# A change to a kernel

A Trainium2 kernel in raw Bass. Each change is traced through the code before it is run; then its result is given, and at the end why.

## The inputs

From the reference program:

~~~python
kernel_name = 'mk_xattn_ffn_d1_seqx_r4_61b588'
~~~

The reference program's inputs, by name, type and shape:

~~~text
x: float32 [4, 1024, 256]
ctx_1024: float32 [4, 77, 256]
fside_Bx16_0: float32 [4, 16]
L0_xattn_ln1_w: float32 [256]
L0_xattn_ln1_b: float32 [256]
L0_xattn_ln2_w: float32 [256]
L0_xattn_ln2_b: float32 [256]
L0_xattn_Wq: float32 [256, 1024]
L0_xattn_Wkv: float32 [256, 2048]
L0_xattn_Wout: float32 [1024, 256]
L0_ffn_Wr: float32 [256, 9]
L0_ffn_Wg: float32 [9, 256, 704]
L0_ffn_Wu: float32 [9, 256, 704]
L0_ffn_Wd: float32 [9, 704, 256]
~~~

## The kernel

This version passes the check below. Parts that the changes do not touch are left out, as marked.

~~~python
import math
from contextlib import ExitStack
import concourse.bass as bass
from concourse import mybir
F32 = mybir.dt.float32
F32R = mybir.dt.float32r
F16 = mybir.dt.float16
I32 = mybir.dt.int32
U32 = mybir.dt.uint32
ALU = mybir.AluOpType
ACT = mybir.ActivationFunctionType
AX_X = mybir.AxisListType.X
P = 128
B, S, D = 4, 1024, 256
M, H, DH = 77, 16, 64
INNER = H * DH
E, FI = 9, 704
KT = D // P
# ... lines 19 to 21 left out
EX = E + 1
HKE = HK + EX
DE = D + EX
KC = (HK + P - 1) // P
KLAST = HK - (KC - 1) * P
PAIRS = H // 2
BM = B * M
CR = (BM + P - 1) // P
# ... lines 30 to 35 left out
KV_PIECES = [slice(n * INNER + i * INNER // 2, n * INNER + (i + 1) * INNER // 2) for i in range(2) for n in range(2)]
X_PARTS = [(0, TB), (TB, TB + 6), (TB + 6, 2 * TB), (2 * TB, 3 * TB), (3 * TB, T)]
WQ_PARTS = [(0, PAIRS // 2), (PAIRS // 2, PAIRS)]
CONST_AT = (3, 5)
ACT_HEADS = 2
POOL_HEADS = [(2, 5), (5, PAIRS)]
STATS_DONE = 4
VALS_FROM = 4
# ... lines 44 to 50 stand in the diff
PT_GROUPS = [(c, min(c + 4, KC)) for c in range(0, KC, 4)]
NG = len(PT_GROUPS)
W = 256
WB = W // P
REGION = B * S + W
# ... lines 56 to 68 left out
FC = (FI + P - 1) // P
# ... lines 70 to 85 left out
NT = len(TILES)
# ... lines 87 to 98 left out
def program(nc, x, ctx_rows, fside, ln1_w, ln1_b, ln2, wq, wkv, wout, wr, wg, wu, wd, wout_turned, out):
    valmat_dram = nc.dram_tensor("valmat_dram", (B, H, M, DE), F32).ap()
    expert_in = nc.dram_tensor("expert_in", (ROWS, ROW), F32).ap()
    with ExitStack() as ctx:
        def sem(name):
            return ctx.enter_context(nc.semaphore(name))
        def sb(name, shape, dt=F32, on=ctx):
            return on.enter_context(nc.sbuf_tensor(name, shape, dt))
        banks = ctx.enter_context(nc.psum_tensor("banks", [P, 8, 512], F32))
        bank = [banks[:, i, :] for i in range(8)]
# ... lines 109 to 117 left out
        wout_sb = xs[:, wout_from:].rearrange("p (c n) -> p c n", c=PAIRS)
# ... lines 119 to 123 left out
        ones = sb("ones", [P, P])
        before = sb("before", [P, P], F16)
# ... lines 126 to 139 left out
        wr_sb = sb("wr_sb", [P, KT, EX])
        wr_sum = sb("wr_sum", [P, EX])
# ... lines 142 to 184 left out
        wkv_hi = sb("wkv_hi", [P, KT, 2 * INNER], F32R, prep)
        wkv_lo = sb("wkv_lo", [P, KT, 2 * INNER], F32R, prep)
# ... lines 187 to 189 left out
        c_t = sb("c_t", [P, KT, BM], F32, prep)
        wout_t = sb("wout_t", [P, KT, INNER], F32, prep)
# ... lines 192 to 205 left out
        c_parts = [sb(f"c_{n}", [P, KT, BM], F32R, early) for n in ("hi", "lo")]
        ln_cols = sb("ln_cols", [P, 2, KT], F32, early)
# ... lines 208 to 281 left out
        def turned_tokens(t):
            blocks = TILES[t][0]
            return bank[5 - t % 2][:, 0:KT * blocks * P].rearrange("p (k n) -> p k n", k=KT)
        def tokens_t(t, part):
            return tok_t[t % 2][part][:, :, 0:TILES[t][0] * P]
        def turned_hid(t):
            return (unit_banks(t, 1)[:, 1, :].rearrange("p (c n) -> p c n", n=P), bank[5 - t % 2][:, KT * P:KT * P + P],
                    bank[5 - t % 2][0:FHALF, KT * P + P:KT * P + 2 * P])
        def product(to, a, b, first, last):
            nc.tensor.matmul(to, a[0], b[0], start=first, stop=False)
            nc.tensor.matmul(to, a[0], b[1], start=False, stop=False)
            return nc.tensor.matmul(to, a[1], b[0], start=False, stop=last)
        x_loaded = [sem(f"x_loaded{i}") for i in range(len(X_PARTS))]
        ctx_loaded = sem("ctx_loaded")
# ... lines 296 to 307 stand in the diff
        wq_loaded = sem("wq_loaded")
        wout_loaded = sem("wout_loaded")
        wout_turned_loaded = sem("wout_turned_loaded")
        wr_cols_hi = sem("wr_cols_hi")
        wr_cols_split = sem("wr_cols_split")
# ... lines 313 to 330 left out
        prep_made = sem("prep_made")
        prep_moved = sem("prep_moved")
        heads_made = sem("heads_made")
        pool_heads_made = sem("pool_heads_made")
        keys_made = sem("keys_made")
        keys_moved = sem("keys_moved")
# ... lines 337 to 408 left out
        pads_zeroed = sem("pads_zeroed")
        gu_done = sem("gu_done")
        silu_done = sem("silu_done")
        hid_ready = sem("hid_ready")
        down_done = sem("down_done")
        res_ready = sem("res_ready")
# ... lines 415 to 420 stand in the diff
        SOON_STORES = STORES // CR * (CR - 1)
        SOON_VALS = SOON_STORES * STORE_PAIRS
        MATS = H * KT
        STATS_AT = 2 * TB
        X_OFF_AT = STATS_AT + 4
# ... lines 426 to 433 left out
            return (wgu_loaded if gate_up else wd_loaded)[pair % WEIGHT_SLOTS], (pair // WEIGHT_SLOTS + 1) * WEIGHT_LOADS
        def gate_up_split(t, u):
            return (early_split, u + 1) if t < EARLY else (weights_split, gate_pieces_to(t + 1))
        def down_split(t):
            return (early_down_split, 2) if t < EARLY else (down_split_made, down_pieces_to(t + 1))
        def tokens_loaded(t):
            return tok_loaded[t % 2], (t // 2 + 1) * 16
        def prep_bank(n):
            return bank[n % 4]
        def mat_bank(m):
            return bank[4 + m % 4 if m < TURN_AT else LAST_BANKS[m - TURN_AT]]
        def keys_for(i):
            return SCORE_BANKS[i][1] * KT
        def val_place(m):
            return m // STORE_PAIRS, m % STORE_PAIRS
        def store_place(n):
            return (n // (CR - 1), n % (CR - 1)) if n < SOON_STORES else (n - SOON_STORES, CR - 1)
# ... lines 451 to 454 left out
        def context_rows(r):
            return min(P, BM - r * P)
# ... lines 457 to 468 left out
        def val_banks(m):
            first = 2 * (m % 2) if m < SOON_VALS else 3 + 3 * (m % 2)
            return banks[:, first:first + 2, 0:DE]
        def late_vals(s):
            return range(SOON_VALS + s * LATE_VALS, min(SOON_VALS + (s + 1) * LATE_VALS, VALS))
        def result_bank(t, a):
            if t == NT - 1 and a:
                return bank[7 - t % 2][:, 0:D]
            return bank[6 + t % 2][:, a * D:(a + 1) * D]
        block = ctx.enter_context(nc.Block())
        @block.sync
        def _(sp):
# ... lines 481 to 483 left out
            sp.dma_start(c_sb[0:BM - whole, CR - 1, :], rows[whole:]).then_inc(ctx_loaded, 16)
# ... lines 485 to 487 left out
            for i, cols in enumerate(KV_PIECES):
# ... lines 489 to 491 left out
            sp.dma_start(wr_sb[:, :, 0:E], wr.rearrange("(k p) e -> p k e", p=P)).then_inc(wr_loaded, 16)
            sp.dma_start(wq_sb[:], wq).then_inc(wq_loaded, 16)
            sp.dma_start(wout_t[:], wout_turned.rearrange("(k p) c -> p k c", p=P)).then_inc(wout_turned_loaded, 16)
            sp.dma_start(wout_sb[:, :, 0:D], wout.rearrange("(c p) n -> p c n", p=P)).then_inc(wout_loaded, 16)
# ... lines 496 to 535 left out
            for i in range(SPARE // W):
                at = E * REGION + i * W
                sp.dma_start(expert_in[at:at + W, :].rearrange("(a p) d -> p a d", p=P), blank[:]).then_inc(spare_stored, 16)
# ... lines 539 to 547 left out
            def load_gate_up(e, to, loaded, needed=None):
                gate, up = (w[bass.ds(e, 1), :, :].rearrange("a (k p) f -> p (a k) f", p=P) for w in (wg, wu))
                to = gate_up_of(to)
                sp.dma_start(to[:, :, 0:FI], gate, cond=needed).then_inc(loaded, 16)
                sp.dma_start(to[:, :, FI:FI + FHALF], up[:, :, FULL:FI], cond=needed).then_inc(loaded, 16)
                sp.dma_start(to[:, :, FI + FHALF:GU], up[:, :, 0:FULL], cond=needed).then_inc(loaded, 16)
            def load_down(e, to, loaded, needed=None):
                rows = wd[bass.ds(e, 1), :, :].rearrange("a f n -> (a f) n")
                to = down_of(to)
                sp.dma_start(to[:, 0:FC - 1, :], rows[0:FULL, :].rearrange("(c p) n -> p c n", p=P), cond=needed).then_inc(loaded, 16)
                for n in range(2):
                    sp.dma_start(to[n * FHALF:(n + 1) * FHALF, FC - 1, :], rows[FULL:FI, :], cond=needed).then_inc(loaded, 16)
# ... lines 560 to 576 left out
            def load_pair_gate_up(pair):
                e, to, needed = pair_place(pair)
                load_gate_up(e, to, wgu_loaded[pair % WEIGHT_SLOTS], needed)
            def load_pair_down(pair):
                e, to, needed = pair_place(pair)
# ... lines 582 to 658 left out
        def _(pool):
            nc.gpsimd.memset(ident[:], 0.0).then_inc(consts_zero, 1)
            nc.gpsimd.memset(ones[:], 1.0).then_inc(consts_zero, 1)
# ... lines 662 to 664 left out
            nc.gpsimd.memset(wr_sb[:, :, E:], 0.0).then_inc(consts_zero, 1)
            nc.gpsimd.memset(euler[:], math.e).then_inc(consts_zero, 1)
            pool.wait_ge(consts_zero, 7)
            nc.gpsimd.affine_select(out=ident[:], in_=ident[:], compare_op=ALU.not_equal, fill=1.0, base=0,
                                    pattern=[[-1, P]], channel_multiplier=1).then_inc(consts_made, 1)
            nc.gpsimd.affine_select(out=before_f, in_=ones[:], compare_op=ALU.is_gt, fill=0.0, base=0,
                                    pattern=[[1, P]], channel_multiplier=-1).then_inc(consts_made, 1)
            for to, step, n in ((expert_ids, 1, E), (region_start, REGION, E), (picks_sum, REGION // P, E), (tile_ids, 1, NP)):
                nc.gpsimd.iota(to[:], pattern=[[step, n]], base=0, channel_multiplier=0,
# ... lines 674 to 678 left out
            for to, first in ((tile_steps, 0), (half_steps, P)):
                nc.gpsimd.iota(to[:], pattern=[[W, MAX_TILES]], base=first, channel_multiplier=0,
                               allow_small_or_imprecise_dtypes=True).then_inc(consts_made, 1)
            for to, first, n in ((token_ids[:], 0, T), (blank[:, :, TOKEN], B * S, WB)):
                nc.gpsimd.iota(to, pattern=[[P, n]], base=first, channel_multiplier=1,
                               allow_small_or_imprecise_dtypes=True).then_inc(blank_made, 1)
            pool.wait_ge(consts_made, 2)
# ... lines 686 to 696 stand in the diff
            pool.wait_ge(ln2_gap_made, 1)
            for c0, c1 in WQ_PARTS:
                nc.gpsimd.tensor_tensor(wq_gap[:, c0:c1, :], wq_sb[:, c0:c1, :],
                                        ln2_rows[:, 1, :].unsqueeze(1).to_broadcast([P, c1 - c0, D]), ALU.mult).then_inc(wq_gap_made, 1)
            pool.wait_ge(wq_gap_made, len(WQ_PARTS))
# ... lines 702 to 707 left out
            for n, (c0, c1) in enumerate(POOL_HEADS):
                for i in range(2):
# ... lines 710 to 712 left out
                    nc.gpsimd.tensor_tensor(wq_head[rows, c0:c1, i, :], wq_sb[rows, c0:c1, :],
                                            wq_const[rows, c0:c1].unsqueeze(2).to_broadcast([DH, c1 - c0, D]), ALU.add
# ... lines 715 to 718 left out
            def x_variance(b):
# ... lines 720 to 723 left out
                nc.gpsimd.tensor_tensor(odd, x_stats[:, own, 4], x_stats[:, own, 1], ALU.subtract).then_inc(x_chain, 1)
                nc.gpsimd.tensor_tensor(var, x_stats[:, own, 2], x_stats[:, own, 5], ALU.add).then_inc(x_chain, 1)
                nc.gpsimd.tensor_tensor(mean, x_stats[:, own, 1], x_stats[:, own, 4], ALU.add).then_inc(x_chain, 1)
# ... lines 727 to 730 left out
                nc.gpsimd.tensor_tensor(var, var, odd, ALU.add).then_inc(x_chain, 1)
            def x_root(b, part):
                cols = slice(b * TB + part * TB // 2, b * TB + (part + 1) * TB // 2)
                done = b * X_CHAIN + 6 + 2 * part
                pool.wait_ge(x_chain, done)
                nc.gpsimd.tensor_scalar(x_var[:, cols], x_var[:, cols], (1.0 + EPS) / 4, EPS * EPS, ALU.mult, ALU.add).then_inc(x_chain, 1)
                pool.wait_ge(x_chain, done + 1)
                nc.gpsimd.tensor_tensor(x_rstd[:, cols], x_var[:, cols], minus_half[:, 0:TB // 2], ALU.pow).then_inc(x_chain, 1)
            def x_offset(b):
# ... lines 740 to 746 left out
                nc.gpsimd.tensor_scalar(off, off, -0.5, 1.0, ALU.mult, ALU.add).then_inc(x_off_made, 1)
                nc.gpsimd.tensor_scalar(mean, mean, 0.5, None, ALU.mult).then_inc(x_chain, 1)
            def x_lacks(b):
                own = slice(b * TB, (b + 1) * TB)
                pool.wait_ge(x_chain, b * X_CHAIN + X_CHAIN)
                nc.gpsimd.tensor_tensor(x_mean[:, own], x_dev[:, own], x_mean[:, own], ALU.subtract).then_inc(x_lack_begun, 1)
                if not b:
                    pool.wait_ge(prep_moved, PREP)
                pool.wait_ge(x_lack_begun, b + 1)
                nc.gpsimd.tensor_tensor(x_lack[:, own, :], x_mean[:, own].unsqueeze(2).to_broadcast([P, TB, E]),
                                        wr_sum[:, 0:E].unsqueeze(1).to_broadcast([P, TB, E]), ALU.mult).then_inc(x_lack_made, 1)
# ... lines 758 to 783 left out
            def gate_sum(t, c):
                pool.wait_ge(gap_exp_done, t + 1)
                nc.gpsimd.tensor_tensor(gate_den[c % 2][:], gap_exp[c % 2][:], ones[:, 0:1], ALU.add).then_inc(gate_den_made, 1)
# ... lines 787 to 793 left out
            def y_root(t):
                pool.wait_ge(y_stats_made, t + 1)
                nc.gpsimd.tensor_tensor(y_var[:], y_mv[:, 1:2], eps[:], ALU.add).then_inc(y_var_made, 1)
# ... lines 797 to 851 left out
            def add_results(t):
                i = t % 2
                for a in range(TILES[t][0]):
                    pool.wait_ge(res_ready, BLOCKS_TO[t] + a + 1)
                    nc.gpsimd.indirect_dma_start(out, bass.IndirectOffsetOnAxis(ap=tok_id[:, t % NOTES, a:a + 1], axis=0),
                                                 res[i][:, a, :], None, compute_op=ALU.add).then_inc(added, 16)
# ... lines 858 to 866 left out
        def _(act):
            def round_kv(pieces):
                for i in pieces:
                    act.wait_ge(wkv_loaded[i], 16)
                    nc.scalar.activation(wkv_hi[:, :, KV_PIECES[i]], wkv_sb[:, :, KV_PIECES[i]], ACT.Copy).then_inc(wkv_hi_made, 1)
            act.wait_ge(consts_zero, 7)
            nc.scalar.activation(wq_head[:].rearrange("p c i n -> p (c i) n"),
# ... lines 874 to 886 stand in the diff
                src = prep_bank(PREP_V + c)
                nc.scalar.activation(v_whole[:, :, c, :], src[:, 0:(CR - 1) * P].rearrange("p (r n) -> p r n", n=P), ACT.Copy)
                nc.scalar.activation(v_last[:, c, :], src[:, (CR - 1) * P:BM], ACT.Copy).then_inc(prep_moved, 1)
            def query_consts(g):
                act.wait_ge(wq_gap_made, g + 1)
                for c in range(*WQ_PARTS[g]):
                    ins = nc.scalar.activation(wq_gap[:, c, :], wq_gap[:, c, :], ACT.Copy, scale=1.0 / D, accum_out=wq_const[:, c:c + 1])
                ins.then_inc(wq_const_made, 1)
            def query_head(c):
# ... lines 896 to 898 left out
                for i in range(2):
                    rows = slice(i * DH, (i + 1) * DH)
                    ins = nc.scalar.activation(wq_head[rows, c, i, :], wq_sb[rows, c, :], ACT.Identity, bias=wq_const[rows, c:c + 1])
                ins.then_inc(heads_made, 1)
            for c in range(PAIRS):
                move_values(c)
                if c in CONST_AT:
                    query_consts(CONST_AT.index(c))
            act.wait_ge(halves_filled, 1)
# ... lines 908 to 915 stand in the diff
            def round_router():
                for k in range(KT):
                    ins = nc.scalar.activation(keymat[0][:, :, k * HKE + HK:(k + 1) * HKE],
                                               wr_sb[:, k, :].unsqueeze(1).to_broadcast([P, B, EX]), ACT.Copy)
                ins.then_inc(wr_cols_hi, 1)
            def val_move(m):
# ... lines 922 to 926 left out
                nc.scalar.activation(staging(n)[0:rows, 2 * c:2 * c + 2, :], val_banks(m)[0:rows], ACT.Copy).then_inc(val_moved[m % 2], 1)
            def normed_plus_one(t, i):
                act.wait_ge(x_off_made, t // TB + 1)
                nc.scalar.activation(zn[i][:], xs[:, t * D:(t + 1) * D], ACT.Identity,
                                     bias=x_off[:, t:t + 1], scale=x_rstd[:, t:t + 1]).then_inc(zn_ready, 1)
            def turn_move(s, c):
                act.wait_ge(turn_done, s + 2)
                nc.scalar.activation(zn_t[(c + 1) % 2][0][:], bank[5][:, 0:KT * P].rearrange("p (k n) -> p k n", n=P),
                                     ACT.Copy).then_inc(turn_moved, 1)
            for m in range(MATS):
                h, k = key_place(m)
                at = k * HKE + h * M
# ... lines 939 to 941 left out
                nc.scalar.activation(keymat[0][:, :, at:at + M], mat_bank(m)[:, 0:BM].rearrange("p (b k) -> p b k", b=B),
                                     ACT.Copy).then_inc(mat_hi, 1)
# ... lines 944 to 951 left out
            def softmax_exp(t, c, i):
                act.wait_ge(row_min_made, t * len(SCORE_BANKS) + i + 1)
                h0, h1 = SCORE_BANKS[i]
                for h in range(h0, h1):
                    ins = nc.scalar.activation(prob[c % 2][:, h * M:(h + 1) * M], bank[i][:, (h - h0) * M:(h - h0 + 1) * M],
                                               ACT.Exp, bias=row_min[c % 2][:, h:h + 1], scale=-1.0,
                                               accum_out=row_sum[c % 2][:, h:h + 1])
                ins.then_inc(exp_done, 1)
            def val_round(b, g):
                act.wait_ge(valmat_loaded, (b + 1) * VAL_LOAD)
                nc.scalar.activation(val_chunk(valmat_hi, b, g), val_chunk(valmat_f, b, g), ACT.Copy).then_inc(valmat_hi_made, 1)
# ... lines 963 to 969 left out
            def step(s, c):
# ... lines 971 to 994 left out
                if has(s, 3) and s - 3 < T - POOL_GAPS:
                    act.wait_ge(gap_ready, s - 2)
                    act.wait_ge(y_rstd_made, s - 2)
                    nc.scalar.activation(gap_exp[(c - 3) % 2][:], gap[(c - 3) % 2][:], ACT.Exp, scale=y_rstd[:]).then_inc(gap_exp_done, 1)
# ... lines 999 to 1004 left out
            def tok_move(t):
                act.wait_ge(tok_turned, t + 1)
                nc.scalar.activation(tokens_t(t, 0), turned_tokens(t), ACT.Copy).then_inc(tok_moved, 1)
# ... lines 1008 to 1012 left out
            def round_pieces(t, u, src):
                act.wait_ge(*weights_loaded(t, True))
                for p0, p1 in PIECES[2 * u:2 * u + 2]:
                    nc.scalar.activation(wgt_hi[half_of(t)][:, p0:p1], src[:, p0:p1], ACT.Copy).then_inc(weights_hi, 1)
            def round_down(t, src):
# ... lines 1018 to 1020 left out
                for p0, p1 in PIECES[2 * KT:]:
                    nc.scalar.activation(wgt_hi[half_of(t)][:, p0:p1], src[:, p0:p1], ACT.Copy).then_inc(down_hi, 1)
# ... lines 1023 to 1029 left out
            def early_down_round():
                act.wait_ge(early_d_loaded, WEIGHT_LOADS)
                for p0, p1 in PIECES[2 * KT:]:
                    nc.scalar.activation(wgt_hi[0][:, p0:p1], spare_wgt[:, p0:p1], ACT.Copy).then_inc(early_hi, 1)
# ... lines 1034 to 1044 left out
            def hid_round(t, u):
                q, i = (UNITS_TO[t] + u) % 2, t % 2
                act.wait_ge(hid_made, UNITS_TO[t] + u + 1)
                if u < UNITS - 1:
                    nc.scalar.activation(hid[i][0][:, 2 * u:2 * u + 2, :], hid_f[q][:], ACT.Copy).then_inc(hid_hi, 1)
                else:
                    nc.scalar.activation(hid[i][0][:, FC - 2, :], hid_f[q][:, 0, :], ACT.Copy)
                    nc.scalar.activation(hid[i][0][0:FHALF, FC - 1, :], hid_f[q][0:FHALF, 1, :], ACT.Copy).then_inc(hid_hi, 1)
            def single_hid_round(t):
# ... lines 1054 to 1056 left out
                nc.scalar.activation(hid[i][0][:, 0:FC - 2, 0:P], whole, ACT.Copy).then_inc(hid_hi, 1)
                act.wait_ge(hid_turned, singles * 2 + 2)
                nc.scalar.activation(hid[i][0][:, FC - 2, 0:P], fifth, ACT.Copy)
                nc.scalar.activation(hid[i][0][0:FHALF, FC - 1, 0:P], half, ACT.Copy).then_inc(hid_hi, 1)
# ... lines 1061 to 1089 left out
            def single_step(t):
                last = t == NT - 1
                src = None if last else weights_of(t + 1)
                single_silu(t)
                if not last:
# ... lines 1095 to 1097 left out
                if last:
# ... lines 1099 to 1101 left out
                if not last:
# ... lines 1103 to 1127 left out
                    pair_step(t)
                else:
                    single_step(t)
            res_move(NT - 1)
        @block.tensor
        def _(pe):
            def fill(n):
                if n >= 4:
                    pe.wait_ge(prep_moved, n - 3)
                return prep_bank(n)
            def idle(n):
                for _ in range(n):
                    nc.tensor.matmul(bank[3][:, 0:P], ones_h[:], ones_h[:], start=True, stop=True)
            pe.wait_ge(ones_made, 1)
            idle(IDLE[0])
            pe.wait_ge(consts_made, 9)
            pe.wait_ge(small_loaded, 48)
            nc.tensor.transpose(bank[2][:, 0:2 * KT], ln_rows[:], ident[0:2 * KT, 0:2 * KT])
            nc.tensor.matmul(bank[2][:, P:P + B * H], ones[0:1, :], side_row[:], start=True, stop=True).then_inc(small_turned, 1)
            idle(IDLE[1])
            pe.wait_ge(ctx_normed, 1)
            for k in range(KT):
                for r in range(CR):
                    rows = context_rows(r)
                    mm = nc.tensor.transpose(bank[k][:, r * P:r * P + rows], c_sb[0:rows, r, k * P:(k + 1) * P],
# ... lines 1153 to 1188 stand in the diff
                n, c = val_place(m)
                group, r = store_place(n)
                rows = context_rows(r)
                c += group * STORE_PAIRS
                if m < 2:
                    pe.wait_ge(prep_moved, PREP)
                else:
                    pe.wait_ge(val_moved[m % 2], (m - 2) // 2 + 1)
                for i in range(2):
                    half = slice(i * DH, (i + 1) * DH)
                    mm = nc.tensor.matmul(val_banks(m)[0:rows, i, :], v_t[r][half, c, :], wout_sb[half, c, :],
                                          start=True, stop=True)
                mm.then_inc(val_made, 1)
            def turn(s, c):
# ... lines 1203 to 1206 left out
                for k in range(KT):
                    mm = nc.tensor.transpose(bank[5][:, k * P:(k + 1) * P], zn[(c + 1) % 2][:, k * P:(k + 1) * P], ident[:])
                mm.then_inc(turn_done, 1)
            for m in range(MATS):
                h, k = key_place(m)
                if m < 4:
                    pe.wait_ge(keys_moved, PAIRS - 3 + m)
# ... lines 1214 to 1225 left out
                nc.tensor.matmul(mat_bank(m)[:, 0:BM], wq_head[:, h // 2, h % 2, k * P:(k + 1) * P], k_head[:, h // 2, h % 2, :],
# ... lines 1227 to 1230 left out
            def scores(s, c, i):
                h0, h1 = SCORE_BANKS[i]
                cols = (h1 - h0) * M + (EX if h1 == H else 0)
                for k in range(KT):
                    at = k * HKE + h0 * M
                    mm = product(bank[i][:, 0:cols], [z[:, k, :] for z in zn_t[c % 2]],
                                 [z[:, s // TB, at:at + cols] for z in keymat], k == 0, k == KT - 1)
                return mm
            def turn_probs(t, c, g):
# ... lines 1240 to 1242 left out
                for m in range(c0, c1):
                    n = P if m < KC - 1 else KLAST
                    mm = nc.tensor.transpose(bank[3 + (c * NG + g) % 2][0:n, (m - c0) * P:(m - c0 + 1) * P],
                                             prob[c % 2][:, m * P:m * P + n], ident[:])
                mm.then_inc(prob_turned, 1)
            def tok_turn(t):
# ... lines 1249 to 1254 left out
                for k in range(KT):
                    for a in range(blocks):
                        mm = nc.tensor.transpose(turned_tokens(t)[:, k, a * P:(a + 1) * P], tok[i][:, a, k * P:(k + 1) * P], ident[:])
                mm.then_inc(tok_turned, 1)
# ... lines 1259 to 1266 left out
            def gate_up(t, u, between=None):
# ... lines 1268 to 1272 left out
                for f in range(2 * u, 2 * u + 2):
# ... lines 1274 to 1276 left out
                    for at, col in starts:
                        for k in range(KT):
                            mm = product(unit_banks(t, u)[:, f % 2, at:at + W], [x[:, k, col:col + P] for x in w],
                                         [x[:, k, :] for x in tok_t[i]], k == 0, k == KT - 1)
                mm.then_inc(gu_done, 1)
            def attend(t, c, g):
                pe.wait_ge(prob_split, t * NG + (g + 1))
                half = t // TB % 2
                for m in range(*PT_GROUPS[g]):
                    n = P if m < KC - 1 else KLAST
                    mm = product(bank[6][:, 0:DE], [p[0:n, m, :] for p in prob_t[c % 2]],
                                 [v[0:n, half, m, :] for v in (valmat_hi, valmat_lo)], m == 0, m == KC - 1)
                return mm
            def ranks(t):
                pe.wait_ge(picks_ready, t + 1)
                nc.tensor.matmul(bank[7][:, 16:16 + E], before[:], picks[:], start=True, stop=False)
                mm = nc.tensor.matmul(bank[7][:, 16:16 + E], ones_h[:], picks_sum[:], start=False, stop=True)
                if t == T - 1:
                    nc.tensor.matmul(bank[7][:, 32:32 + E], ones_h[:], picks[:], start=True, stop=False)
                    mm = nc.tensor.matmul(bank[7][:, 32:32 + E], ones_h[:], picks_sum[:], start=False, stop=True)
                mm.then_inc(ranks_done, 1)
            def step(s, c):
# ... lines 1299 to 1331 left out
                if has(s, 2):
                    if c > 2:
                        pe.wait_ge(att_added, s - 2)
                    for g in range(NG):
                        if (s - 2) % TB == 0:
                            pe.wait_ge(valmat_split, (s - 2) // TB * len(VAL_CHUNKS) + 2 + g)
                        mm = attend(s - 2, c - 2, g)
                    mm.then_inc(att_done, 1)
# ... lines 1340 to 1348 left out
            def single_gate_up(t):
# ... lines 1350 to 1353 left out
                for n in range(3):
# ... lines 1355 to 1357 left out
                    to = unit_banks(t, n // 2)[:, n % 2, 0:cols.stop - cols.start]
                    for k in range(KT):
                        mm = product(to, [tokens_t(t, part)[:, k, :] for part in range(2)], [x[:, k, cols] for x in w], k == 0, k == KT - 1)
                    if n:
                        mm.then_inc(gu_done, 1)
            def hid_turn(t):
                whole, fifth, half = turned_hid(t)
                pe.wait_ge(hid_made, UNITS_TO[t] + 2)
                for c in range(FC - 2):
                    mm = nc.tensor.transpose(whole[:, c, :], single_hid[:, c * P:(c + 1) * P], ident[:])
                mm.then_inc(hid_turned, 1)
                nc.tensor.transpose(fifth, single_hid[:, FULL - P:FULL], ident[:])
                nc.tensor.transpose(half, single_hid[:, FULL:FI], ident[:]).then_inc(hid_turned, 1)
            def down(t):
# ... lines 1372 to 1382 left out
                to = [result_bank(t, a) for a in range(blocks)]
# ... lines 1384 to 1387 left out
                def last_inner(a):
                    for x in w:
                        mm = nc.tensor.matmul(to[a], h[a][0][:, FC - 1, :], x[:, FC - 1, :], start=False, stop=x is w[1])
# ... lines 1391 to 1400 left out
                for a in range(blocks):
                    inner(a, 0, FC - 1)
                    mm = last_inner(a)
                mm.then_inc(down_done, 1)
# ... lines 1405 to 1432 left out
        def _(dve):
# ... lines 1434 to 1446 left out
            nc.vector.tensor_scalar(c_rstd[:], c_mv[:, :, 1], EPS, None, ALU.add).then_inc(ctx_stats, 1)
            dve.wait_ge(small_turned, 1)
            nc.vector.tensor_copy(ln_cols[:].rearrange("p i k -> p (i k)"), bank[2][:, 0:2 * KT])
            nc.vector.tensor_copy(side[:].rearrange("p b h -> p (b h)"), bank[2][:, P:P + B * H]).then_inc(small_made, 1)
            dve.wait_ge(ctx_rstd, 1)
            for r in range(CR):
                rows = context_rows(r)
                ins = nc.vector.tensor_scalar(c_sb[0:rows, r, :], c_sb[0:rows, r, :], c_mv[0:rows, r, 0:1], c_rstd[0:rows, r:r + 1],
                                              ALU.subtract, ALU.mult)
            ins.then_inc(ctx_normed, 1)
            settle()
            nc.vector.tensor_scalar(side_scale[:], side[:], 1.0, -QK_SCALE, ALU.add, ALU.mult)
            nc.vector.tensor_scalar(side_shift[:], side[:], -QK_SCALE, None, ALU.mult)
            def rest_kv(pieces):
                for i in pieces:
                    cols = KV_PIECES[i]
                    dve.wait_ge(wkv_hi_made, i + 1)
# ... lines 1464 to 1477 stand in the diff
            for c in range(PAIRS):
                dve.wait_ge(keys_made, c + 1)
                for i in range(2):
                    own = slice(i * DH, (i + 1) * DH)
                    other = slice((1 - i) * DH, (2 - i) * DH)
                    keys = bank[4 + c % 4][own, 0:BM].rearrange("p (b k) -> p b k", b=B)
                    for rows, by in ((own, side_scale), (other, side_shift)):
                        ins = nc.vector.tensor_tensor(k_head[rows, c, i, :].rearrange("p (b k) -> p b k", b=B), keys,
                                                      by[own, :, 2 * c + i].unsqueeze(2).to_broadcast([DH, B, M]), ALU.mult)
                ins.then_inc(keys_moved, 1)
            def mat_rest(m):
                dve.wait_ge(mat_hi, m + 1)
                h, k = key_place(m)
                at = k * HKE + h * M
                hi, lo = (z[:, :, at:at + M] for z in keymat)
                src = mat_bank(m)[:, 0:BM].rearrange("p (b k) -> p b k", b=B)
                nc.vector.tensor_tensor(lo, src, hi.bitcast(F32), ALU.subtract).then_inc(mat_lo, 1)
            def token_stats(t0, t1):
                for t in range(t0, t1):
                    dve.wait_ge(x_loaded[next(i for i, part in enumerate(X_PARTS) if t < part[1])], 16)
# ... lines 1498 to 1517 left out
            def zn_rest(s, c):
                dve.wait_ge(turn_moved, s + 2)
                to = zn_t[(c + 1) % 2]
                nc.vector.tensor_tensor(to[1][:], bank[5][:, 0:KT * P].rearrange("p (k n) -> p k n", n=P), to[0][:].bitcast(F32),
                                        ALU.subtract).then_inc(zn_split, 1)
# ... lines 1523 to 1533 left out
            def val_rest(b, g):
                dve.wait_ge(valmat_hi_made, b * len(VAL_CHUNKS) + g + 1)
                nc.vector.tensor_tensor(val_chunk(valmat_lo, b, g), val_chunk(valmat_f, b, g), val_chunk(valmat_hi, b, g).bitcast(F32),
                                        ALU.subtract).then_inc(valmat_split, 1)
# ... lines 1538 to 1552 left out
            def normalise(t, c):
# ... lines 1554 to 1556 left out
                nc.vector.tensor_scalar(xn[c % 4][:, 0, 0:D], xs[:, bass.ds(t * D, D)], y_mv[:, 0:1], y_rstd[:],
                                        ALU.subtract, ALU.mult).then_inc(xn_ready, 1)
# ... lines 1559 to 1563 left out
            def own_logits(t, c):
                h0, h1 = SCORE_BANKS[-1]
                at = (h1 - h0) * M
# ... lines 1567 to 1573 left out
            def all_logits(t, c):
# ... lines 1575 to 1578 left out
                nc.vector.tensor_tensor(logits[:], bank[6][:, D:D + E], centre[:], ALU.subtract).then_inc(att_added, 1)
            def top_two(c):
# ... lines 1581 to 1584 left out
                nc.vector.tensor_scalar(gap[c % 2][:], top8[:, 1:2], top8[:, 0:1], None, ALU.subtract).then_inc(gap_ready, 1)
            def route():
# ... lines 1587 to 1590 left out
                nc.vector.tensor_tensor(picks[:], pick[:, 0, :], pick[:, 1, :], ALU.add).then_inc(picks_ready, 1)
# ... lines 1592 to 1697 left out
            def table_rows():
# ... lines 1699 to 1704 left out
                nc.vector.scalar_tensor_tensor(out=tile_table[0:1, 1, :], in0=tile_ids[0:1, :], scalar=float(W), in1=shifted[0:1, :],
                                               op0=ALU.mult, op1=ALU.add).then_inc(table_ready, 1)
            def table_slots():
# ... lines 1708 to 1718 left out
                nc.vector.tensor_tensor(tile_table[:, 2, :], rank[:], turns[:, 1, :], ALU.add).then_inc(fresh_ready, 1)
# ... lines 1720 to 1742 left out
            def single_rows():
# ... lines 1744 to 1758 left out
                nc.vector.scalar_tensor_tensor(out=single_table[:, 1, :], in0=tile_ids[:, 0:NS], scalar=float(P), in1=single_f[:, 1, :],
                                               op0=ALU.mult, op1=ALU.add).then_inc(singles_ready, 1)
# ... lines 1761 to 1768 left out
            def early_down_rest():
                zero_pads(0)
                for n, (p0, p1) in enumerate(PIECES[2 * KT:]):
                    rows = FHALF if n else P
                    dve.wait_ge(early_hi, UNITS + n + 1)
                    nc.vector.tensor_tensor(wgt_lo[0][0:rows, p0:p1], spare_wgt[0:rows, p0:p1],
                                            wgt_hi[0][0:rows, p0:p1].bitcast(F32), ALU.subtract).then_inc(early_down_split, 1)
            def tok_rest(t):
                dve.wait_ge(tok_moved, t + 1)
                nc.vector.tensor_tensor(tokens_t(t, 1), turned_tokens(t), tokens_t(t, 0).bitcast(F32), ALU.subtract).then_inc(tok_split, 1)
# ... lines 1779 to 1790 left out
            def rest_down(t, src):
                i = t % 2
                for n, (p0, p1) in enumerate(PIECES[2 * KT:]):
                    rows = FHALF if n else P
                    dve.wait_ge(down_hi, down_pieces_to(t) + n + 1)
                    nc.vector.tensor_tensor(wgt_lo[i][0:rows, p0:p1], src[0:rows, p0:p1],
                                            wgt_hi[i][0:rows, p0:p1].bitcast(F32), ALU.subtract).then_inc(down_split_made, 1)
# ... lines 1798 to 1806 left out
            def single_hidden(t):
                up_at = FI + FHALF
                dve.wait_ge(silu_done, SILUS_TO[t] + 1)
                first = unit_banks(t, 0)[:, 1, :]
# ... lines 1811 to 1817 left out
            def hid_rest(t, u):
# ... lines 1819 to 1824 left out
                else:
                    nc.vector.tensor_tensor(lo[:, FC - 2, :], hid_f[q][:, 0, :], hi[:, FC - 2, :].bitcast(F32), ALU.subtract)
                    nc.vector.tensor_tensor(hi[FHALF:P, FC - 1, :], hid_f[q][0:FHALF, 1, :], hi[0:FHALF, FC - 1, :].bitcast(F32),
                                            ALU.subtract).then_inc(hid_ready, 1)
            def single_hid_rest(t):
# ... lines 1830 to 1832 left out
                nc.vector.tensor_tensor(lo[:, 0:FC - 2, 0:P], whole, hi[:, 0:FC - 2, 0:P].bitcast(F32), ALU.subtract).then_inc(hid_ready, 1)
# ... lines 1834 to 1875 left out
            def single_step(t):
                last = t == NT - 1
# ... lines 1878 to 1946 left out
~~~

## The check

Each version is built for the chip and then run in the instruction-level simulator with its race detector on. The run must end, and the outputs must be finite and agree with the reference within bounds. A version can fail by a data race, a semaphore race, a deadlock, NaN or inf, wrong values, a read of memory that it has not written, or a refusal by the build. The simulator fills memory that was never written with NaN and refuses most reads of bytes that still belong to an earlier tile.

## Change 1, to the kernel above

~~~diff
--- before.py
+++ after.py
@@ -44,7 +44,7 @@
 STORE_HEADS = 4
 STORE_BUFFERS = 4
 LATE_VALS = 4
-IDLE = (30, 32, 28)
+IDLE = (30, 32, 4)
 POOL_GAPS = 2
 HEADS_IN_BANK = 512 // M
 SCORE_BANKS = [(h, min(h + HEADS_IN_BANK, H)) for h in range(0, H, HEADS_IN_BANK)]
@@ -296,12 +296,11 @@
         wkv_loaded = [sem(f"wkv_loaded{i}") for i in range(len(KV_PIECES))]
         wkv_hi_made = sem("wkv_hi_made")
         wkv_split = sem("wkv_split")
-        wkv_values_split = sem("wkv_values_split")
+        wkv_late_split = sem("wkv_late_split")
         ctx_made = sem("ctx_made")
         wr_loaded = sem("wr_loaded")
         small_turned = sem("small_turned")
         small_made = sem("small_made")
-        act_turned = sem("act_turned")
         dve_turned = sem("dve_turned")
         ctx_hi = sem("ctx_hi")
         ctx_split = sem("ctx_split")
@@ -415,6 +414,7 @@
         PREP_V = 0
         PREP = PREP_V + PAIRS + 1
         router_bank = bank[(PREP - 1) % 4]
+        ROUTER_COL = BM + 4
         STORE_PAIRS = STORE_HEADS // 2
         STORES = H // STORE_HEADS * CR
         VALS = STORES * STORE_PAIRS
@@ -686,11 +686,12 @@
             nc.gpsimd.tensor_copy(before[:], before_f).then_inc(consts_made, 1)
             pool.wait_ge(ctx_stats, 1)
             nc.gpsimd.tensor_tensor(c_rstd[:], c_rstd[:], minus_half[:, 0:CR], ALU.pow).then_inc(ctx_rstd, 1)
-            for i in range(1, len(KV_PIECES), 2):
+            pool.wait_ge(wkv_split, 2)
+            for i in range(2, len(KV_PIECES)):
                 cols = KV_PIECES[i]
                 pool.wait_ge(wkv_hi_made, i + 1)
                 nc.gpsimd.tensor_tensor(wkv_lo[:, :, cols], wkv_sb[:, :, cols], wkv_hi[:, :, cols].bitcast(F32),
-                                        ALU.subtract).then_inc(wkv_values_split, 1)
+                                        ALU.subtract).then_inc(wkv_late_split, 1)
             pool.wait_ge(ln2_loaded, 16)
             nc.gpsimd.tensor_tensor(ln2_rows[:, 1, :], ln2_rows[:, 1, :], ln2_rows[:, 0, :], ALU.subtract).then_inc(ln2_gap_made, 1)
             pool.wait_ge(wq_loaded, 16)
@@ -874,13 +875,10 @@
                                  ones[:, 0:1].unsqueeze(1).to_broadcast([P, H, D]), ACT.Copy, scale=1.0 / D).then_inc(halves_filled, 1)
             round_kv(range(1))
             act.wait_ge(small_made, 1)
-            act.wait_ge(ctx_made, 1)
-            nc.scalar.activation(c_t[:, 0, :], prep_bank(0)[:, 0:BM], ACT.Identity,
-                                 bias=ln_cols[:, 1, 0:1], scale=ln_cols[:, 0, 0:1]).then_inc(act_turned, 1)
-            act.wait_ge(act_turned, 1)
-            nc.scalar.activation(c_parts[0][:, 0, :], c_t[:, 0, :], ACT.Copy).then_inc(ctx_hi, 1)
-            act.wait_ge(dve_turned, 1)
-            nc.scalar.activation(c_parts[0][:, 1, :], c_t[:, 1, :], ACT.Copy).then_inc(ctx_hi, 1)
+            for k in range(KT):
+                act.wait_ge(ctx_made, k + 1)
+                nc.scalar.activation(c_parts[0][:, k, :], prep_bank(k)[:, 0:BM], ACT.Identity,
+                                     bias=ln_cols[:, 1, k:k + 1], scale=ln_cols[:, 0, k:k + 1]).then_inc(ctx_hi, 1)
             round_kv(range(1, len(KV_PIECES)))
             def move_values(c):
                 act.wait_ge(prep_made, PREP_V + c + 1)
@@ -908,8 +906,8 @@
             for c in range(ACT_HEADS):
                 query_head(c)
             act.wait_ge(router_made, 1)
-            nc.scalar.activation(wr_sum[:], router_bank[:, PAIRS * EX:(PAIRS + 1) * EX], ACT.Copy)
-            nc.scalar.activation(wout_sb[:, :, D:], router_bank[:, 0:PAIRS * EX].rearrange("p (c e) -> p c e", e=EX), ACT.Copy
+            nc.scalar.activation(wr_sum[:], router_bank[:, ROUTER_COL + PAIRS * EX:ROUTER_COL + (PAIRS + 1) * EX], ACT.Copy)
+            nc.scalar.activation(wout_sb[:, :, D:], router_bank[:, ROUTER_COL:ROUTER_COL + PAIRS * EX].rearrange("p (c e) -> p c e", e=EX), ACT.Copy
                                  ).then_inc(prep_moved, 1)
             act.wait_ge(heads_made, ACT_HEADS)
             act.wait_ge(wq_scaled, len(WQ_PARTS))
@@ -1153,36 +1151,68 @@
                                              ident[0:rows, 0:rows])
                 mm.then_inc(ctx_made, 1)
             idle(IDLE[2])
-            pe.wait_ge(ctx_split, KT)
-            def turned_kv(to, c):
+            def key_bank(c):
+                return bank[4 + c % 4][:, 0:BM]
+            def half_product(to, c, part, k, by, first=False, last=False):
+                w = (wkv_hi, wkv_lo)[part]
+                return nc.tensor.matmul(to, w[:, k, c * P:(c + 1) * P], c_parts[by][:, k, :], start=first, stop=last)
+            def first_keys():
                 for k in range(KT):
-                    mm = product(to[:, 0:BM], [w[:, k, c * P:(c + 1) * P] for w in (wkv_hi, wkv_lo)],
-                                 [x[:, k, :] for x in c_parts], k == 0, k == KT - 1)
-                return mm
+                    pe.wait_ge(ctx_hi, k + 1)
+                    if not k:
+                        pe.wait_ge(wkv_hi_made, 1)
+                    for c in range(4):
+                        half_product(key_bank(c), c, 0, k, 0, first=not k)
+                    if not k:
+                        pe.wait_ge(wkv_split, 1)
+                    for c in range(4):
+                        half_product(key_bank(c), c, 1, k, 0)
+                pe.wait_ge(ctx_split, KT)
+                for c in range(4):
+                    half_product(key_bank(c), c, 0, 0, 1)
+                    half_product(key_bank(c), c, 0, 1, 1, last=True).then_inc(keys_made, 1)
+            def turned_kv(to, c, split):
+                for k in range(KT):
+                    for by in range(2):
+                        half_product(to, c, 0, k, by, first=not k and not by)
+                pe.wait_ge(*split)
+                half_product(to, c, 1, 0, 0)
+                return half_product(to, c, 1, 1, 0, last=True)
             def turned_keys(c):
-                pe.wait_ge(wkv_split, 1 if c < PAIRS // 2 else 2)
-                if c >= 4:
-                    pe.wait_ge(keys_moved, c - 3)
-                turned_kv(bank[4 + c % 4], c).then_inc(keys_made, 1)
+                pe.wait_ge(wkv_hi_made, 3)
+                pe.wait_ge(keys_moved, c - 3)
+                turned_kv(key_bank(c), c, (wkv_late_split, 1)).then_inc(keys_made, 1)
             def turned_values(c):
-                pe.wait_ge(wkv_values_split, 1 if c < PAIRS // 2 else 2)
-                turned_kv(fill(PREP_V + c), PAIRS + c).then_inc(prep_made, 1)
-            for c in range(4):
-                turned_keys(c)
+                pe.wait_ge(wkv_hi_made, 2 if c < PAIRS // 2 else 4)
+                turned_kv(fill(PREP_V + c)[:, 0:BM], PAIRS + c, (wkv_split, 2) if c < PAIRS // 2 else (wkv_late_split, 2)
+                          ).then_inc(prep_made, 1)
+            def router(c):
+                for k in range(KT):
+                    nc.tensor.matmul(router_bank[:, ROUTER_COL + c * EX:ROUTER_COL + (c + 1) * EX], wout_t[:, k, c * P:(c + 1) * P],
+                                     wr_sb[:, k, :], start=k == 0, stop=k == KT - 1)
+            first_keys()
             for c in range(4):
                 turned_values(c)
-            for c in range(4, PAIRS):
-                turned_keys(c)
-                turned_values(c)
+            turned_keys(4)
+            turned_keys(5)
+            turned_values(4)
             pe.wait_ge(wr_loaded, 16)
             pe.wait_ge(wout_turned_loaded, 16)
-            to = fill(PREP - 1)
-            for c in range(PAIRS):
-                for k in range(KT):
-                    nc.tensor.matmul(to[:, c * EX:(c + 1) * EX], wout_t[:, k, c * P:(c + 1) * P], wr_sb[:, k, :],
-                                     start=k == 0, stop=k == KT - 1)
+            router(0)
+            turned_keys(6)
+            router(1)
+            turned_values(5)
+            router(2)
+            turned_keys(7)
+            router(3)
+            turned_values(6)
+            router(4)
+            turned_values(7)
+            for c in range(5, PAIRS):
+                router(c)
+            at = ROUTER_COL + PAIRS * EX
             for k in range(KT):
-                mm = nc.tensor.matmul(to[:, PAIRS * EX:(PAIRS + 1) * EX], ones[:], wr_sb[:, k, :], start=k == 0, stop=k == KT - 1)
+                mm = nc.tensor.matmul(router_bank[:, at:at + EX], ones[:], wr_sb[:, k, :], start=k == 0, stop=k == KT - 1)
             mm.then_inc(router_made, 1)
             pe.wait_ge(wout_loaded, 16)
             def val(m):
@@ -1464,14 +1494,16 @@
                     nc.vector.tensor_tensor(wkv_lo[:, :, cols], wkv_sb[:, :, cols], wkv_hi[:, :, cols].bitcast(F32),
                                             ALU.subtract).then_inc(wkv_split, 1)
             rest_kv(range(1))
-            dve.wait_ge(ctx_made, 2)
-            nc.vector.tensor_scalar(c_t[:, 1, :], prep_bank(1)[:, 0:BM], ln_cols[:, 0, 1:2], ln_cols[:, 1, 1:2],
-                                    ALU.mult, ALU.add).then_inc(dve_turned, 1)
             for k in range(KT):
+                dve.wait_ge(ctx_made, k + 1)
+                nc.vector.tensor_scalar(c_t[:, k, :], prep_bank(k)[:, 0:BM], ln_cols[:, 0, k:k + 1], ln_cols[:, 1, k:k + 1],
+                                        ALU.mult, ALU.add).then_inc(dve_turned, 1)
+            for k in range(KT):
+                dve.wait_ge(dve_turned, k + 1)
                 dve.wait_ge(ctx_hi, k + 1)
                 nc.vector.tensor_tensor(c_parts[1][:, k, :], c_t[:, k, :], c_parts[0][:, k, :].bitcast(F32),
                                         ALU.subtract).then_inc(ctx_split, 1)
-            rest_kv(range(2, len(KV_PIECES), 2))
+            rest_kv(range(1, 2))
             dve.wait_ge(consts_zero, 6)
             dve.wait_ge(consts_made, 1)
             settle()
~~~

### Trace

1. The hunks in order.
- `IDLE[2]` goes from 28 to 4: fewer filler matmuls into `bank[3]`.
- `wkv_values_split` becomes `wkv_late_split`; `act_turned` is dropped.
- `ROUTER_COL = BM + 4` = 312.
- Pool: new `wait_ge(wkv_split, 2)`; it makes `wkv_lo` for pieces 2 and 3 instead of 1 and 3.
- ScalarE: writes `c_parts[0][:, k, :]` straight from `prep_bank(k)`, k = 0, 1, after `small_made` and `ctx_made`.
- ScalarE: the router reads move to `ROUTER_COL` in `router_bank`.
- PE: `first_keys`, reordered `turned_kv`, `router(c)` interleaved; banks 0 to 7; the `fill(PREP - 1)` wait is gone.
- VectorE: writes `c_t[:, k, :]` from `prep_bank(k)` for both k; `rest_kv(range(1, 2))`.

2. Constants. KT = 2, BM = 308, PAIRS = 8, EX = 10, PREP = 9, so `router_bank` = `bank[8 % 4]` = `bank[0]`. Router columns run 312 to 392, the sum block 392 to 402, inside 512. `KV_PIECES`: piece 0 = 0:512 (keys 0 to 3), piece 1 = 1024:1536 (values 0 to 3), piece 2 = 512:1024 (keys 4 to 7), piece 3 = 1536:2048 (values 4 to 7).

3. The context banks. PE transposes into `bank[k]` and increments `ctx_made` once per k. Before the change ScalarE read `prep_bank(0)` and VectorE read `prep_bank(1)`, one engine per bank. After it:
- ScalarE: `act.wait_ge(ctx_made, k + 1)`, then reads `prep_bank(k)[:, 0:BM]`, increments `ctx_hi`.
- VectorE: `dve.wait_ge(ctx_made, k + 1)`, then reads `prep_bank(k)[:, 0:BM]`, increments `dve_turned`.
Does a line keep the two engines off the same bank? For k = 0 both are released by `ctx_made` = 1 and read bank 0, partitions 0 to 127, columns 0:308. ScalarE waits on neither `dve_turned` nor `ctx_split` in this block; the old `act.wait_ge(dve_turned, 1)` is removed. VectorE's `dve.wait_ge(ctx_hi, k + 1)` stands in the second loop, after both of its PSUM reads. ScalarE's earlier waits (`consts_zero`, `wkv_loaded[0]`, `small_made`) involve VectorE only at the `bank[2]` copies. VectorE's earlier wait in `rest_kv(range(1))` is `wkv_hi_made` = 1, raised by `round_kv(range(1))`, ahead of ScalarE's bank reads. The same holds for k = 1 on bank 1. The Trainium skill, "PSUM — Partial Sum Buffer", states that a ScalarE read and a VectorE read of one bank and quadrant at once raise the collision error, and that colliding readers mostly get wrong data. Both pairs are unordered read-against-read conflicts. The kernel's own pattern elsewhere separates such pairs: `zn_rest` waits `turn_moved`, `mat_rest` waits `mat_hi`, `tok_rest` waits `tok_moved`.

4. Operands and first writers of the context parts. An `activation` with PSUM input, pointer `bias` and `scale`, and an F32R output: pointer operands appear in the removed line, F32R outputs in `round_kv`; on the legality of the combination the Trainium skill does not say. `ln_cols` is written by the first `tensor_copy`, and `small_made` rides on the second copy of the same queue; ScalarE waits for it. `c_parts[1][:, k]` waits `dve_turned` k+1 for `c_t` and `ctx_hi` k+1 for the high part, so both inputs are written first. The low part is `c_t` minus the high part, so the sum still gives `c_t`.

5. The weight semaphores. `wkv_hi_made` counts pieces 0 to 3 from ScalarE, values 1 to 4. `wkv_split` is 1 after piece 0 and 2 after piece 1, both from VectorE; `rest_kv` waits `wkv_hi_made` i+1 = 2 for piece 1. Pool waits 3 then 4 and raises `wkv_late_split` to 1 and 2. Keys 0 to 3 wait (`wkv_hi_made` 1, `wkv_split` 1); keys 4 to 7 wait (3, late 1); values 0 to 3 wait (2, `wkv_split` 2); values 4 to 7 wait (4, late 2). Each matches its piece in step 2, and each semaphore has a single incrementing engine. No cycle arises: VectorE reaches `wkv_split` 2 before its first `keys_made` wait, and ScalarE reaches `round_kv` before `move_values`.

6. `first_keys`. Banks 4 to 7 hold one group each: hi·hi k=0 with `start`, lo·hi k=0, hi·hi k=1, lo·hi k=1, then hi·lo for both k, six terms as in `product`. One `start` per bank, and `keys_made` rises 1 to 4 on the last matmul of each group. `pe.wait_ge(ctx_split, KT)` comes before `turned_values(0)` overwrites bank 0, and `ctx_split` = 2 implies `dve_turned` = 2 and `ctx_hi` = 2, so banks 0 and 1 are drained by then. `turned_keys(4)` waits `keys_moved` 1 for bank 4, and `turned_keys(7)` waits 4 for bank 7. `turned_kv` also has six terms with one `start`.

7. The router in bank 0. `turned_values(4)` uses `fill(4)`: wait `prep_moved` 1, then bank 0, columns 0:308, and `prep_made` = 5. ScalarE's `move_values(4)` waits `prep_made` 5 and reads bank 0, columns 0:256 and 256:308, raising `prep_moved` to 5. The old code put the router behind `fill(8)`, which is `pe.wait_ge(prep_moved, 5)`. Is that wait replaced? After `turned_values(4)` PE waits only `wr_loaded` and `wout_turned_loaded`, then `router(0)` writes bank 0, columns 312:322. Later waits are `keys_moved` 3 and 4, and `prep_moved` 2 (`fill(5)`), 3 (`fill(6)`) and 4 (`fill(7)`); none reaches 5. So `router(0)` to `router(7)` and the sum block write bank 0 on all 128 partitions with nothing ordering them against the reads of `move_values(4)`. The bytes are disjoint, but the same PSUM page says a different address in the same bank and quadrant still collides. This is a second bank conflict, PE write against ScalarE read.

8. The written-bits in bank 0. Each `router(c)` issues its `start` and its second matmul back to back, and the value-4 group has ended before `router(0)`. Matmuls complete in program order, as the Trainium skill's "TensorE: Matmul & The Clock Gate" states. A `start` clears bits only, so the value-4 data and earlier router blocks survive. Values 5 to 7 go to banks 1 to 3. ScalarE reads columns 312:402 after `router_made`, all of them written.

9. `IDLE[2]` = 4. The filler writes `bank[3]`, which no engine reads until `move_values(3)` after `prep_made` 4; only timing changes. Space does not grow.

10. Weighing. The semaphore counts, accumulation groups and column ranges close. Two sets of unordered bank accesses remain, both missing an order on every schedule. First in time is step 3: ScalarE and VectorE reading banks 0 and 1, both released by `ctx_made`. Second is step 7: router writes against `move_values(4)` in bank 0, after the loss of `prep_moved` 5. A detector that ignored read pairs would still meet the second, provided it checks by bank. The forecast is a data race reported as a PSUM bank conflict, most likely at the context reads of bank 0.

Verdict before the run: it fails with a data race (chance of passing: 6 in 100).

### Result

The version failed with a data race.

~~~text
PsumBankConflict: PSUM bank conflict (core 0): Activation READ(banks) and the earlier DVE READ(banks) both use PSUM bank 0, partitions 0-31, and nothing orders them: the earlier instruction is DVE instruction #18 and engine Activation is only synchronized with DVE instructions through #14.
Prior Instruction I-17836 : DVE TensorScalarPtr wait:S[ctx_made]>=1 out=[dt.float32@c_t_set:[[616, 128], [1, 308]]] in=[dt.float32@banks_set:[[4096, 128], [1, 308]], dt.float32@ln_cols_set:[[4, 128], [1, 1]], dt.float32@ln_cols_set+2:[[4, 128], [1, 1]]] op0=AluOpType.mult reverse0=False op1=AluOpType.add reverse1=False apply_transpose=False is_tensor_scalar_addr=False is_scalar_tensor_tensor=False is_tensor_tensor_scan=False negate_second_output=False  update:S[dve_turned]++1
Current Instruction I-6741 : ACT Activation wait:S[ctx_made]>=1 out=[dt.float32r@c_hi_set:[[616, 128], [1, 308]]] in=[dt.float32@banks_set:[[4096, 128], [1, 308]], dt.float32@ln_cols_set+2:[[4, 128], [1, 1]], dt.float32@ln_cols_set:[[4, 128], [1, 1]], 0] func=ActivationFunctionType.Identity  update:S[ctx_hi]++1
~~~

## Trying a fix

Step 3 found it: DVE #18 is the `c_t` read and Activation the `c_parts[0]` read of PSUM bank 0, both released by `ctx_made` 1. VectorE should wait `ctx_hi`, as `zn_rest` waits `turn_moved`. Step 7's router write in bank 0 also needs `prep_moved` 5 back.

~~~diff
--- before.py
+++ after.py
@@ -1199,4 +1199,5 @@
             pe.wait_ge(wr_loaded, 16)
             pe.wait_ge(wout_turned_loaded, 16)
+            pe.wait_ge(prep_moved, 5)
             router(0)
             turned_keys(6)
@@ -1496,5 +1497,5 @@
             rest_kv(range(1))
             for k in range(KT):
-                dve.wait_ge(ctx_made, k + 1)
+                dve.wait_ge(ctx_hi, k + 1)
                 nc.vector.tensor_scalar(c_t[:, k, :], prep_bank(k)[:, 0:BM], ln_cols[:, 0, k:k + 1], ln_cols[:, 1, k:k + 1],
                                         ALU.mult, ALU.add).then_inc(dve_turned, 1)
~~~

`ctx_hi` k+1 puts each VectorE bank read after ScalarE's and implies `ctx_made`; ScalarE waits on nothing from that loop, so no cycle arises. `prep_moved` 5 drains `move_values(4)` before `router(0)`; PE has already issued values 4, and `query_consts(0)` needs only Pool work that does not appear to wait for PE. The main risk is memory reuse or a wait in left-out lines after the weight pieces changed engines. Chance of passing: 85 in 100.

The patched version passed the check.

The pass confirms the `ctx_hi` order; no run tested `prep_moved` 5 alone, and the patched version was not run on a chip. It cures the fault, giving up overlapped context reads of one bank and holding `router(0)` and `turned_keys(6)` behind `query_consts(0)`. "does not appear to wait for PE" is false: Pool waits `wkv_split` 2, which VectorE raises after PE's `ctx_made`. That PE work precedes the new wait, so it closes no cycle, and the patched run ended without a deadlock.

## Why change 1 failed

The rule comes from the Trainium skill, "PSUM — Partial Sum Buffer": two engines must not use one bank and quadrant at once, even when both only read. Before the change each context bank had one reader, ScalarE for bank 0 and VectorE for bank 1. On a chip, an overlap raises `PSUM_COLLISION` (status 1004) and gives mostly wrong reads (not run here).

The trace in hindsight. Step 3 decided it. The result settles two doubts: the detector counts read pairs (step 10), and the build accepts the F32R `activation` with pointer operands (step 4). Step 7's router conflict was never reported by a run; the patched version orders it with `prep_moved` 5. Step 7's list of later waits omits `wkv_hi_made` and `wkv_late_split`, and neither orders PE behind `move_values(4)`. Step 5's "No cycle arises" and step 9's "no engine reads until `move_values(3)`" rested partly on left-out lines.

To carry over. When a raw Bass change gives one PSUM bank and quadrant a second engine, reading or writing, check that a wait, direct or through other engines, starts one access only after the other has completed. A shared wait on the producer's semaphore alone leaves two readers unordered.
